# A change to a kernel

A Trainium2 kernel in raw Bass. Each change is traced through the code before it is run; then its result is given, and at the end why.

## The inputs

From the reference program:

~~~python
kernel_name = 'mk_gnn_ffn_d2_gnn_r8_57d61c'
~~~

The reference program's inputs, by name, type and shape:

~~~text
x: float32 [6250, 256]
src: int32 [100000]
dst: int32 [100000]
L0_gnn_W_l: float32 [256, 256]
L0_gnn_b_l: float32 [256]
L0_gnn_W_r: float32 [256, 256]
L0_gnn_b_r: float32 [256]
L0_gnn_att: float32 [4, 64]
L0_gnn_bias: float32 [256]
L0_ffn_sW1: float32 [256, 256]
L0_ffn_sb1: float32 [256]
L0_ffn_sW2: float32 [256, 128]
L0_ffn_sb2: float32 [128]
L0_ffn_sW3: float32 [128, 256]
L0_ffn_sb3: float32 [256]
L0_ffn_eW1: float32 [4, 256, 128]
L0_ffn_eb1: float32 [4, 128]
L0_ffn_eW2: float32 [4, 128, 64]
L0_ffn_eb2: float32 [4, 64]
L0_ffn_eW3: float32 [4, 64, 256]
L0_ffn_eb3: float32 [4, 256]
L0_ffn_gW: float32 [256, 4]
L0_ffn_gb: float32 [4]
L1_gnn_W_proj: float32 [256, 256]
L1_gnn_b_proj: float32 [256]
L1_gnn_W_l: float32 [256, 256]
L1_gnn_b_l: float32 [256]
L1_gnn_W_r: float32 [256, 256]
L1_gnn_gamma: float32 [256]
L1_gnn_beta: float32 [256]
L1_ffn_Wr: float32 [256, 8]
L1_ffn_W1s: float32 [256, 1024]
L1_ffn_b1s: float32 [1024]
L1_ffn_W2s: float32 [1024, 256]
L1_ffn_b2s: float32 [256]
L1_ffn_W1p: float32 [8, 256, 1024]
L1_ffn_b1p: float32 [8, 1024]
L1_ffn_W2p: float32 [8, 1024, 256]
L1_ffn_b2p: float32 [8, 256]
~~~

## The kernel

This version passes the check below. Parts that the changes do not touch are left out, as marked.

~~~python
from contextlib import ExitStack
import numpy as np
import concourse.bass as bass
from concourse import mybir
F32, I32 = mybir.dt.float32, mybir.dt.int32
ALU = mybir.AluOpType
ACT = mybir.ActivationFunctionType
AX = mybir.AxisListType
P = 128
N, E, F = 6250, 100000, 256
KF = F // P
H, C = 4, 64
NT = -(-N // P)
NP = NT * P
TAIL = N - (NT - 1) * P
T = 7
NB = 4
EP = 784
# ... lines 19 to 26 left out
TU = 7
NG = NT // TU
GW = TU * P // 2
assert CH * T == EP and CH % NB == 0 and NG * TU == NT and 0 < ELAST < EP
class Chain:
    def __init__(self, eng, sem):
        self.eng, self.sem, self.n, self.base = eng, sem, 0, 0
# ... lines 34 to 36 left out
    def wait(self):
        if isinstance(self.base, int) and self.base + self.n == 0:
            return
        self.eng.wait_ge(self.sem, self.base + self.n)
    def enter(self, i, per_trip):
        self.before, self.per_trip = self.base + self.n, per_trip
        self.base, self.n = self.before + i * per_trip, 0
    def leave(self, trips):
        assert self.n == self.per_trip, (self.n, self.per_trip)
        self.base, self.n = self.before + trips * self.per_trip, 0
def graph_block_kernel(nc, a, out, stage=9):
    ctx = ExitStack()
    with ctx:
        def dram(name, shape, dt=F32):
            return nc.dram_tensor(name, shape, dt, kind="Internal").ap()
        def sem(name):
            return ctx.enter_context(nc.semaphore(name))
        def sb(name, shape, dt=F32, c=ctx):
            return c.enter_context(nc.sbuf_tensor(name, shape, dt))
        def ps(name, shape, c):
            return c.enter_context(nc.psum_tensor(name, shape, F32))
# ... lines 58 to 64 left out
        X = sb("X", [P, NT, F])
        ident = sb("ident", [P, P])
        ones = sb("ones", [P, P])
# ... lines 68 to 73 left out
        keep, pen = sb("keep", [P, EP]), sb("pen", [P, EP])
        c_v, c_a, c_t, c_p = sem("dve_step"), sem("act_step"), sem("pe_step"), sem("pool_step")
        settle = sem("wait_stood_alone")
        loaded, stored = sem("loaded"), sem("stored")
        total = {"loaded": 0, "stored": 0, "v": 0, "a": 0, "t": 0, "p": 0}
        def load(eng, dst, src):
            eng.dma_start(dst, src).then_inc(loaded, 16)
            total["loaded"] += 16
        def store(eng, dst, src):
            eng.dma_start(dst, src).then_inc(stored, 16)
            total["stored"] += 16
        def chain(eng, s, key):
            c = Chain(eng, s)
            c.n = total[key]
            return c
        def alone(eng):
            eng.sem_inc(settle, 1)
        def prime(eng, *sems):
            for s in sems:
                eng.sem_inc(s, 1)
        def done(eng, s, n):
            eng.wait_ge(s, n + 1)
        def row(vec, n):
            return vec.rearrange("(a n) -> a n", a=1).broadcast_to([P, n])
# ... lines 98 to 100 left out
        with ExitStack() as c:
            node_b = sb("node_b", [P, NT, P], c=c)
            dst_f = sb("dst_f", [P, EP], c=c)
            rows = sb("rows", [P, 2, EP], c=c)
# ... lines 105 to 122 left out
            def _(pool):
# ... lines 124 to 130 left out
                nc.gpsimd.affine_select(out=ident[:, :], in_=ident[:, :], compare_op=ALU.not_equal, fill=1.0,
                                        base=0, pattern=[[-1, P]], channel_multiplier=1).then_inc(s_id, 1)
                nc.gpsimd.iota(node[:, :], [[P, NT]], base=0, channel_multiplier=1,
                               allow_small_or_imprecise_dtypes=True).then_inc(s_id, 1)
# ... lines 135 to 143 left out
            def _(pe):
                pe.wait_ge(s_id, 6)
                pe.wait_ge(s_dst, 2)
                nc.tensor.matmul(dlb[:, :], dl_col[:, 0:1].broadcast_to([P, P]), ident[:, :],
                                 start=True, stop=True).then_inc(c_t, 1)
                total["t"] = 1
            @block.vector
            def _(dve):
# ... lines 152 to 185 left out
                steps = [
# ... lines 187 to 194 left out
                    lambda: nc.vector.tensor_tensor(fb[:, :], fb[:, :], fa[:, :], ALU.mult),
                    lambda: nc.vector.tensor_scalar(fb[:, :], fb[:, :], float(P), None, ALU.add),
                    lambda: nc.vector.tensor_copy(idx_carry[:, :], fb[:, :]),
                ]
                for s in steps:
                    v.wait()
# ... lines 201 to 213 stand in the diff
                xt_ps = [ps(f"xt_ps{b}" + name, [P, 512], c) for b in range(2)]
                mm_ps = [ps(f"mm_ps{b}" + name, [P, 512], c) for b in range(2)]
                xt_ps0 = xt_ps[0]
                ex = ph(c, w, xt_ps0)
                block = c.enter_context(nc.Block())
                def xt_view(b):
                    return xt_ps[b][:, 0:F].rearrange("p (k n) -> p k n", k=KF)
                @block.sync
                def _(sp):
                    ex["loads"](sp)
                    if "rows" in ex:
                        ex["rows"](sp, s_use)
                @block.vector
                def _(dve):
# ... lines 228 to 244 left out
                    nc.vector.scalar_tensor_tensor(out=rstd[:, :], in0=tmp[:, :], scalar=0.25, in1=rstd[:, :],
                                                   op0=ALU.mult, op1=ALU.add).then_inc(s_var, 1)
                    dve.wait_ge(s_std, 1)
                    nc.vector.reciprocal(rstd[:, :], tmp[:, :]).then_inc(s_rstd, 1)
                    dve.wait_ge(s_rstd, 1)
                    with dve.Fori(0, NG) as g:
                        v.enter(g, TU * ex["steps"])
                        for j in range(TU):
                            t, b = g * TU + j, j % 2
                            done(dve, s_tp, t - 1 if j >= 2 else g * TU)
                            nc.vector.tensor_scalar(xn[:, b:b + 1, :], X[:, bass.ds(t, 1), :], mean[:, bass.ds(t, 1)],
                                                    rstd[:, bass.ds(t, 1)], ALU.subtract, ALU.mult).then_inc(s_xn, 1)
# ... lines 257 to 500 left out
            def _(pool):
                nc.gpsimd.affine_select(out=tri[:, :], in_=ones[:, :], compare_op=ALU.is_ge, fill=0.0,
                                        base=0, pattern=[[-1, P]], channel_multiplier=1).then_inc(s_cst, 1)
# ... lines 504 to 546 left out
            def _(act):
                act.wait_ge(s_cst, 3)
                nc.scalar.activation(wrow[:, :, :], mrow[:, :, :], ACT.Exp).then_inc(s_cst, 1)
            @block.sync
            def _(sp):
                sp.wait_ge(s_cst, 8)
                sp.wait_ge(c_v, total["v"])
                store(sp, soft_carry[0:P, :], crow[:, :])
                sp.wait_ge(stored, total["stored"])
        def group_loop(eng, trip):
            with eng.Fori(0, NG // 2) as i:
                trip(i * 2, 0)
                trip(i * 2 + 1, 1)
            assert NG % 2 == 1
            trip(NG - 1, 0)
# ... lines 562 to 567 left out
        with ExitStack() as c:
# ... lines 569 to 576 left out
            def _(sp):
                load(sp, bias[:, :], row(a["L0_gnn_bias"], F))
                def trip(g, b):
                    sp.wait_ge(s_mfree, g + 1)
                    for buf, tab in ((ol, own_l), (orr, own_r)):
                        sp.dma_start(buf[:, b, :, :], tab[:, bass.ds(g * TU, TU), :]).then_inc(s_own[b], 16)
                group_loop(sp, trip)
            @block.gpsimd
            def _(pool):
                def trip(g, b):
# ... lines 587 to 598 left out
            def _(act):
                def trip(g, b):
                    act.wait_ge(s_mexp_in, g + 1)
                    nc.scalar.activation(wexp[:, :, :, :], wexp[:, :, :, :], ACT.Exp).then_inc(s_mexp, 1)
                group_loop(act, trip)
            @block.vector
            def _(dve):
# ... lines 606 to 608 left out
                K = 22
                before = v.n
                def trip(g, b):
                    v.base, v.n = before + g * K, 0
                    fr, num = slice(0, F), lambda x: x[:, b, :, 0:F].rearrange("p t (h c) -> p t h c", h=H)
                    def step(ins):
                        v(ins)
                        v.wait()
# ... lines 617 to 631 left out
                    nc.vector.tensor_tensor(wexp[:, 2], self_l[:, :, :], mtop[:, :, :], ALU.subtract).then_inc(s_mexp_in, 1)
# ... lines 633 to 643 left out
                    xg = X[:, bass.ds(g * TU, TU), :]
                    step(nc.vector.tensor_tensor(xg, xg, bias[:, :].unsqueeze(1).broadcast_to([P, TU, F]), ALU.add))
                    step(nc.vector.tensor_tensor(ge[:, b, :, fr], ge[:, b, :, fr], gc[:, b, :, fr], ALU.add))
                    step(nc.vector.tensor_tensor(ge[:, b, :, fr], ge[:, b, :, fr], ol[:, b, :, fr], ALU.add))
                    step(nc.vector.tensor_tensor(xg, xg, ge[:, b, :, fr], ALU.add))
                    dve.sem_inc(s_mfree, 1)
                    assert v.n == K, v.n
                group_loop(dve, trip)
# ... lines 652 to 664 stand in the diff
                    if bias_in is not None:
                        if j == 0:
                            dve.wait_ge(loaded, total["loaded"])
                        nc.vector.tensor_tensor(gate[:, t, 0:ne], m, gb[:, 0:ne].unsqueeze(1), ALU.add).then_inc(s_use, 1)
                    else:
# ... lines 670 to 676 stand in the diff
                inner = ex["consume"]
                def consume(v, dve, mm, g, j, s_use):
                    s_gate_of[0] = s_use
# ... lines 680 to 686 stand in the diff
            s_z = sem(f"{name}_bias_zeroed")
            nr = ne + 1
            with ExitStack() as c:
                G = lambda n: sb(f"{name}_{n}", [P, NT, ne], c=c)
                pr, eq, s1, s2 = G("pr"), G("eq"), G("s1"), G("s2")
                R = lambda n: sb(f"{name}_{n}", [P, NT], c=c)
                r0, v1, v2, kk = R("r0"), R("v1"), R("v2"), R("kk")
                rank = sb(f"{name}_rank", [P, ne], c=c)
# ... lines 695 to 698 left out
                tp = ps(f"{name}_tp", [P, 512], c)
# ... lines 700 to 702 left out
                def _(pool):
                    nc.gpsimd.memset(bd[:, :, :], 0.0).then_inc(s_z, 1)
                    nc.gpsimd.iota(rank[:, :], [[-1, ne]], base=ne, channel_multiplier=0,
                                   allow_small_or_imprecise_dtypes=True).then_inc(s_z, 1)
# ... lines 707 to 714 left out
                def _(dve):
                    v = chain(dve, c_v, "v")
                    def step(ins):
                        v(ins)
                        v.wait()
                    g = gate[:, :, 0:ne]
                    wide = lambda x: x[:, :].unsqueeze(2).broadcast_to([P, NT, ne])
# ... lines 722 to 740 stand in the diff
                        step(nc.vector.memset(v1[:, :], 1.0))
                    step(nc.vector.tensor_tensor(r0[:, :], v1[:, :], v2[:, :], ALU.add))
                    step(nc.vector.reciprocal(r0[:, :], r0[:, :]))
                    step(nc.vector.tensor_tensor(s1[:, :, :], s1[:, :, :], wide(v1), ALU.mult))
                    step(nc.vector.tensor_tensor(s2[:, :, :], s2[:, :, :], wide(v2), ALU.mult))
                    step(nc.vector.tensor_tensor(s1[:, :, :], s1[:, :, :], s2[:, :, :], ALU.add))
# ... lines 747 to 749 left out
                    before, K = v.n, 2
                    prime(dve, s_bu)
                    def trip(k, b):
# ... lines 753 to 756 left out
                        xg = X[:, bass.ds(k * TU, TU), :]
                        v(nc.vector.tensor_tensor(xg, xg, bp[:, :, :], ALU.add))
                        dve.sem_inc(s_bu, 1)
# ... lines 760 to 762 left out
                def _(act):
                    act.wait_ge(s_ex, 1)
                    nc.scalar.activation(pr[:, :, :], pr[:, :, :], ACT.Exp).then_inc(s_exd, 1)
                    if soft_top:
                        act.wait_ge(s_ex, 2)
                        nc.scalar.activation(v2[:, :], v2[:, :], ACT.Exp).then_inc(s_exd, 1)
                    def trip(k, b):
                        act.wait_ge(s_tp, k + 1)
                        nc.scalar.activation(wts[:, b, :], tp[0:TU * nr, 0:P], ACT.Copy).then_inc(s_wt, 1)
                    group_loop(act, trip)
                @block.tensor
                def _(pe):
                    pe.wait_ge(loaded, total["loaded"])
                    def trip(k, b):
                        pe.wait_ge(c_v, total["v_before_bias"] + k * 2 + 1)
                        alone(pe)
                        nc.tensor.transpose(tp[0:TU * nr, 0:P], stage_w[:, b, :], ident[:, :]).then_inc(s_tp, 1)
# ... lines 780 to 790 left out
        with ExitStack() as c:
            NETS = [(2, P)] + [(1, 64)] * 4
            w1 = [sb(f"f0w1_{n}", [P, KF, ch * P], c=c) for n, (ch, _) in enumerate(NETS)]
            w2 = [sb(f"f0w2_{n}", [P, ch, h2], c=c) for n, (ch, h2) in enumerate(NETS)]
            w3 = [sb(f"f0w3_{n}", [h2, F], c=c) for n, (_, h2) in enumerate(NETS)]
            NB1 = 2 + 4 + 1 + 4
            brow, bcol = sb("f0brow", [NB1, P], c=c), sb("f0bcol", [P, NB1], c=c)
# ... lines 798 to 801 left out
            yp = ps("f0y", [P, TU, F], c)
            block = c.enter_context(nc.Block())
            A = [(n, hf, ch) for n, (chs, _) in enumerate(NETS) for hf in range(2) for ch in range(chs)]
# ... lines 805 to 824 left out
            def _(pool):
                nc.gpsimd.memset(brow[:, :], 0.0).then_inc(s_bt, 1)
# ... lines 827 to 914 left out
            def loads(sp):
                load(sp, wn[:, :, :], a["L1_gnn_W_proj"].rearrange("(o p) i -> p o i", p=P))
                for b in range(2):
                    sp.dma_start(bias[:, b * P:(b + 1) * P], row(a["L1_gnn_b_proj"][b * P:(b + 1) * P], P)).then_inc(s_xst[b], 16)
# ... lines 919 to 1035 left out
            def _(sp):
                sp.wait_ge(s_mc, 5)
                store(sp, max_carry[0:P, :], crow[:, :])
                sp.wait_ge(stored, total["stored"])
# ... lines 1040 to 1045 left out
        with ExitStack() as c:
# ... lines 1047 to 1062 left out
                def trip(g, b):
                    sp.wait_ge(s_fr, g + 1)
                    sp.dma_start(ox[:, b, :, :], own_x[:, bass.ds(g * TU, TU), :]).then_inc(s_ow[b], 16)
# ... lines 1066 to 1127 left out
            def _(act):
# ... lines 1129 to 1133 left out
                def trip(g, b):
                    for j in range(TU):
# ... lines 1136 to 1142 left out
                        for o in range(KF):
                            m = nc.scalar.activation(XT[:, o, bass.ds(t * P, P)], ob[q][:, o * P:(o + 1) * P], ACT.Relu,
                                                     bias=bl[:, o:o + 1])
# ... lines 1146 to 1151 left out
        with ExitStack() as c:
# ... lines 1153 to 1160 left out
            def _(sp):
                with nc.allow_non_contiguous_dma(reason="256 values each"):
                    load(sp, gm[:, :], a["L1_gnn_gamma"].rearrange("(k p) -> p k", p=P))
                    load(sp, bt[:, :], a["L1_gnn_beta"].rearrange("(k p) -> p k", p=P))
# ... lines 1165 to 1191 left out
            def _(dve):
# ... lines 1193 to 1203 left out
                dve.wait_ge(loaded, total["loaded"])
# ... lines 1205 to 1208 left out
                    v.wait()
                nc.vector.tensor_tensor(shf[:, :], bt[:, :], shf[:, :], ALU.subtract).then_inc(s_bp, 1)
                with dve.Fori(0, NG) as g:
                    for j in range(TU):
                        t, q = g * TU + j, j % 2
                        done(dve, s_nt, t + 1)
                        xt = X[:, bass.ds(t, 1), :]
# ... lines 1216 to 1339 stand in the diff
        with nc.Block() as block:
            @block.sync
            def _(sp):
                sp.dma_start(out[0:(NT - 1) * P, :].rearrange("(t p) f -> p t f", p=P), X[:, 0:NT - 1, :]).then_inc(s_out, 16)
                sp.dma_start(out[(NT - 1) * P:N, :], X[0:TAIL, NT - 1, :]).then_inc(s_out, 16)
                sp.wait_ge(s_out, 32)
_INS = ["x", "src", "dst",
# ... lines 1347 to 1367 left out
~~~

## The check

Each version is built for the chip and then run in the instruction-level simulator with its race detector on. The run must end, and the outputs must be finite and agree with the reference within bounds. A version can fail by a data race, a semaphore race, a deadlock, NaN or inf, wrong values, a read of memory that it has not written, or a refusal by the build. The simulator fills memory that was never written with NaN and refuses most reads of bytes that still belong to an earlier tile.

## Change 1, to the kernel above

~~~diff
--- before.py
+++ after.py
@@ -201,13 +201,14 @@
                     v(s())
                 v.wait()
                 total["v"] = v.n
-        def norm_phase(name, width, tokens, ph):
+        def norm_phase(name, width, tokens, ph, keep=None):
             s_var, s_std, s_rstd = sem(f"{name}_var_ready"), sem(f"{name}_std_ready"), sem(f"{name}_rstd_ready")
             s_xn, s_tp, s_ev = sem(f"{name}_xn_ready"), sem(f"{name}_transposed"), sem(f"{name}_xT_ready")
             s_xt, s_mm, s_use = sem(f"{name}_xT_kept"), sem(f"{name}_product"), sem(f"{name}_product_used")
             with ExitStack() as c:
                 st6 = sb("st6" + name, [P, NT, 6], c=c)
-                mean, rstd, tmp = (sb(n + name, [P, NT], c=c) for n in ("mean", "rstd", "tmp"))
+                mean, rstd = keep or (sb(n + name, [P, NT], c=c) for n in ("mean", "rstd"))
+                tmp = sb("tmp" + name, [P, NT], c=c)
                 xn = sb("xn" + name, [P, 2, F], c=c)
                 xts = sb("xts" + name, [P, 2, KF, P], c=c)
                 w = sb("w" + name, [P, KF, width], c=c)
@@ -652,13 +653,30 @@
                 total["v"] = before + NG * K
         XT = sb("XT", [P, KF, NP])
         gate = sb("gate", [P, NT, 8])
-        def gated(name, ne, w_in, bias_in):
+        def top_two(step, pr, eq, sels, vals, r0, kk, rank, ne):
+            wide = lambda x: x[:, :].unsqueeze(2).broadcast_to([P, NT, ne])
+            rk = rank[:, :].unsqueeze(1).broadcast_to([P, NT, ne])
+            step(nc.vector.tensor_reduce(r0[:, :], pr[:, :, :], AX.X, ALU.add))
+            step(nc.vector.reciprocal(r0[:, :], r0[:, :]))
+            step(nc.vector.tensor_tensor(pr[:, :, :], pr[:, :, :], wide(r0), ALU.mult))
+            for val, sel in zip(vals, sels):
+                step(nc.vector.tensor_reduce(val[:, :], pr[:, :, :], AX.X, ALU.max))
+                step(nc.vector.tensor_tensor(eq[:, :, :], pr[:, :, :], wide(val), ALU.is_equal))
+                step(nc.vector.tensor_tensor(eq[:, :, :], eq[:, :, :], rk, ALU.mult))
+                step(nc.vector.tensor_reduce(kk[:, :], eq[:, :, :], AX.X, ALU.max))
+                step(nc.vector.tensor_tensor(sel[:, :, :], rk, wide(kk), ALU.is_equal))
+                step(nc.vector.scalar_tensor_tensor(out=pr[:, :, :], in0=sel[:, :, :], scalar=-2.0, in1=pr[:, :, :],
+                                                    op0=ALU.mult, op1=ALU.add))
+        def gated(name, ne, w_in, bias_in, keep=None, more=None):
             def build(c, w, bank):
                 gb = sb(f"{name}_gb", [P, 8], c=c)
+                pool_more, sp_more = more(c) if more else (None, None)
                 def loads(sp):
                     load(sp, w[:, :, :], w_in.rearrange("(k p) n -> p k n", p=P))
                     if bias_in is not None:
                         load(sp, gb[:, 0:ne], row(bias_in, ne))
+                    if sp_more:
+                        sp_more(sp)
                 def consume(v, dve, mm, g, j, s_use):
                     t = bass.ds(g * TU + j, 1)
                     m = mm[:, 0:ne].unsqueeze(1)
@@ -670,7 +688,10 @@
                         nc.vector.tensor_scalar(gate[:, t, 0:ne], m, 1.0, None, ALU.mult).then_inc(s_use, 1)
                 def last(v, dve):
                     done(dve, s_gate_of[0], NT)
-                return {"loads": loads, "consume": consume, "steps": 0, "last": last}
+                ex = {"loads": loads, "consume": consume, "steps": 0, "last": last}
+                if pool_more:
+                    ex["pool"] = pool_more
+                return ex
             s_gate_of = [None]
             def with_use(c, w, bank):
                 ex = build(c, w, bank)
@@ -680,7 +701,7 @@
                     inner(v, dve, mm, g, j, s_use)
                 ex["consume"] = consume
                 return ex
-            norm_phase(name, ne, XT, with_use)
+            norm_phase(name, ne, XT, with_use, keep)
         def route_phase(name, ne, soft_top, out_bias):
             s_ex, s_exd = sem(f"{name}_exponents_ready"), sem(f"{name}_exp_ready")
             s_tp, s_wt, s_bm, s_bu = (sem(f"{name}_{n}") for n in ("weights_transposed", "weightsT_ready", "bias_product", "bias_used"))
@@ -722,19 +743,8 @@
                     step(nc.vector.tensor_reduce(r0[:, :], g, AX.X, ALU.max))
                     nc.vector.tensor_tensor(pr[:, :, :], g, wide(r0), ALU.subtract).then_inc(s_ex, 1)
                     dve.wait_ge(s_exd, 1)
-                    step(nc.vector.tensor_reduce(r0[:, :], pr[:, :, :], AX.X, ALU.add))
-                    step(nc.vector.reciprocal(r0[:, :], r0[:, :]))
-                    step(nc.vector.tensor_tensor(pr[:, :, :], pr[:, :, :], wide(r0), ALU.mult))
                     dve.wait_ge(s_z, 2)
-                    rk = rank[:, :].unsqueeze(1).broadcast_to([P, NT, ne])
-                    for val, sel in ((v1, s1), (v2, s2)):
-                        step(nc.vector.tensor_reduce(val[:, :], pr[:, :, :], AX.X, ALU.max))
-                        step(nc.vector.tensor_tensor(eq[:, :, :], pr[:, :, :], wide(val), ALU.is_equal))
-                        step(nc.vector.tensor_tensor(eq[:, :, :], eq[:, :, :], rk, ALU.mult))
-                        step(nc.vector.tensor_reduce(kk[:, :], eq[:, :, :], AX.X, ALU.max))
-                        step(nc.vector.tensor_tensor(sel[:, :, :], rk, wide(kk), ALU.is_equal))
-                        step(nc.vector.scalar_tensor_tensor(out=pr[:, :, :], in0=sel[:, :, :], scalar=-2.0, in1=pr[:, :, :],
-                                                            op0=ALU.mult, op1=ALU.add))
+                    top_two(step, pr, eq, (s1, s2), (v1, v2), r0, kk, rank, ne)
                     if soft_top:
                         nc.vector.tensor_tensor(v2[:, :], v2[:, :], v1[:, :], ALU.subtract).then_inc(s_ex, 1)
                         dve.wait_ge(s_exd, 2)
@@ -1216,124 +1226,372 @@
                         nc.vector.tensor_tensor(xt, xt, nb_[q][:, 0:F].unsqueeze(1), ALU.add).then_inc(s_nu, 1)
                 done(dve, s_nu, NT)
                 total["v"] = v.n
-        gated("gate1", 8, a["L1_ffn_Wr"], None)
-        route_phase("route1", 8, False, (a["L1_ffn_b2p"], a["L1_ffn_b2s"]))
         NE, FH = 8, 1024
         NF = FH // P
-        s_wl = [sem("expert_weights_landed0"), sem("expert_weights_landed1")]
-        s_h, s_hr, s_h2, s_y, s_yu, s_be = (sem(n) for n in ("hidden_product", "hidden_ready", "hidden_used", "expert_out_ready",
-                                                             "expert_out_used", "expert_bias_step"))
+        ST = 2 * P
+        MT = -(-(2 * NP + NE * (ST - 1)) // ST)
+        ET = -(-NP // ST)
+        assert MT % 2 == 1 and NP < 2 ** 24
+        slot_x, slot_y = dram("slot_x", (MT * ST, F)), dram("slot_y", (MT * ST, F))
+        bias_tab = dram("bias_tab", (NE, P, NF))
+        pos = [sb(f"slot{k}", [P, NT], I32) for k in range(2)]
+        wsel = [sb(f"weight{k}", [P, NT]) for k in range(2)]
+        tile_e = sb("tile_e", [P, MT], I32)
+        sbcol = sb("sbcol", [P, NF])
+        mean1, rstd1 = sb("mean1", [P, NT]), sb("rstd1", [P, NT])
+        s_zr, s_zf = sem("slot_zeros_ready"), sem("slots_zeroed")
+        def zero_slots(c):
+            zt = sb("slot_zeros", [P, 6, F], c=c)
+            def pool_(pool):
+                nc.gpsimd.memset(zt[:, :, :], 0.0).then_inc(s_zr, 1)
+            def sp_(sp):
+                sp.wait_ge(s_zr, 1)
+                view = slot_x.rearrange("(p q) f -> p q f", p=P)
+                for q in range(0, MT * ST // P, 6):
+                    sp.dma_start(view[:, q:q + 6, :], zt[:, :, :]).then_inc(s_zf, 16)
+            assert MT * ST // P % 6 == 0
+            return pool_, sp_
+        gated("gate1", 8, a["L1_ffn_Wr"], None, keep=(mean1, rstd1), more=zero_slots)
+        s_sh, s_shr, s_sh2, s_sy, s_syu = (sem(n) for n in ("shared_hidden_product", "shared_hidden_ready", "shared_hidden_used",
+                                                            "shared_out_ready", "shared_out_used"))
+        class Shared:
+            def __init__(self, c, tag):
+                self.w1 = sb("shw1" + tag, [P, KF, FH], c=c)
+                self.w2 = sb("shw2" + tag, [P, NF, F], c=c)
+                self.ht = sb("shht" + tag, [P, 2, 2 * GW], c=c)
+                self.hp = [ps(f"shh{b}" + tag, [P, 2, 512], c) for b in range(1)]
+                self.yp = ps("shy" + tag, [P, TU, F], c)
+                self.h_at = lambda f, hf: self.hp[0][:, hf, 0:GW]
+            def loads(self, sp):
+                load(sp, self.w1[:, :, :], a["L1_ffn_W1s"].rearrange("(k p) n -> p k n", p=P))
+                load(sp, self.w2[:, :, :], a["L1_ffn_W2s"].rearrange("(k p) n -> p k n", p=P))
+            def pe(self, pe, g0, g1):
+                with pe.Fori(g0, g1) as g:
+                    for f in range(NF + 1):
+                        if f < NF:
+                            for hf in range(2):
+                                done(pe, s_shr, (g * NF + f) * 2 + hf - 1 if f or hf else g * NF * 2)
+                                for k in range(KF):
+                                    m = nc.tensor.matmul(self.h_at(f, hf), self.w1[:, k, f * P:(f + 1) * P],
+                                                         XT[:, k, bass.ds(g * (2 * GW) + hf * GW, GW)],
+                                                         start=(k == 0), stop=(k == KF - 1))
+                                m.then_inc(s_sh, 1)
+                        if f >= 1:
+                            q = f - 1
+                            done(pe, s_shr, (g * NF + q + 1) * 2)
+                            if q == 0:
+                                done(pe, s_syu, g)
+                            for j in range(TU):
+                                m = nc.tensor.matmul(self.yp[:, j, :], self.ht[:, q % 2, j * P:(j + 1) * P], self.w2[:, q, :],
+                                                     start=(q == 0 and j % 2 == 0),
+                                                     stop=(q == NF - 1 and (j % 2 == 1 or j == TU - 1)))
+                            m.then_inc(s_sh2 if q < NF - 1 else s_sy, 1)
+            def act(self, act, g0, g1):
+                with act.Fori(g0, g1) as g:
+                    for f in range(NF):
+                        for hf in range(2):
+                            done(act, s_sh, (g * NF + f) * 2 + hf + 1)
+                            if f >= 2:
+                                done(act, s_sh2, g * (NF - 1) + f - 1)
+                            elif f == 0:
+                                done(act, s_sh2, g * (NF - 1))
+                            else:
+                                done(act, s_sy, g)
+                            nc.scalar.activation(self.ht[:, f % 2, hf * GW:(hf + 1) * GW], self.h_at(f, hf),
+                                                 ACT.Gelu, bias=sbcol[:, f:f + 1]).then_inc(s_shr, 1)
+            def dve(self, dve, v, g):
+                done(dve, s_sy, g + 1)
+                xg = X[:, g * TU:(g + 1) * TU, :]
+                v.wait()
+                nc.vector.tensor_tensor(xg, xg, self.yp[:, :, :], ALU.add).then_inc(s_syu, 1)
+                done(dve, s_syu, g + 1)
+        G0 = 4
+        s_rt, s_rte = sem("routing_step"), sem("gates_exp_ready")
+        s_nr, s_pi, s_sc = sem("normalized_rows_ready"), sem("slot_index_ready"), [sem("rows_scattered0"), sem("rows_scattered1")]
         with ExitStack() as c:
-            w1 = sb("f1w1", [P, 2, KF, FH], c=c)
-            w2 = sb("f1w2", [P, 2, NF, F], c=c)
+            sh = Shared(c, "a")
             brow, bcol = sb("f1brow", [(NE + 1) * NF, P], c=c), sb("f1bcol", [P, (NE + 1) * NF], c=c)
-            bcur = sb("f1bcur", [P, 2, NF], c=c)
-            ht = sb("f1ht", [P, 2, 2 * GW], c=c)
-            hp = [ps(f"f1h{b}", [P, 2, 512], c) for b in range(2)]
-            yp = ps("f1y", [P, TU, F], c)
+            b2s = sb("f1b2s", [P, F], c=c)
+            low = sb("low", [P, P], c=c)
+            G = lambda n: sb(f"r1_{n}", [P, NT, NE], c=c)
+            pr, eq, s1, s2, sel, tot, rk_ = G("pr"), G("eq"), G("s1"), G("s2"), G("sel"), G("tot"), G("rk")
+            incl = sb("r1_incl", [P, NE, NT], c=c)
+            R = lambda n: sb(f"r1_{n}", [P, NT], c=c)
+            r0, v1, v2, kk, onest = R("r0"), R("v1"), R("v2"), R("kk"), R("ones")
+            rank = sb("r1_rank", [P, NE], c=c)
+            thr, cmp_ = sb("r1_thr", [P, ET], c=c), sb("r1_cmp", [P, NE, ET], c=c)
+            ntl, tend, base = (sb(f"r1_{n}", [P, NE], c=c) for n in ("ntl", "tend", "base"))
+            tno, tcm, tex = sb("r1_tno", [P, MT], c=c), sb("r1_tcm", [P, MT, NE], c=c), sb("r1_tex", [P, MT], c=c)
+            xrow = sb("r1_xrow", [P, 2, TU, F], c=c)
+            pi = sb("r1_pi", [P, 2, 2, TU], I32, c=c)
+            rp = ps("r1_rp", [P, 2, 512], c)
             block = c.enter_context(nc.Block())
-            def experts(eng, one):
-                one(0, 0)
-                with eng.Fori(0, NE // 2) as i:
-                    one(i * 2 + 1, 1)
-                    one(i * 2 + 2, 0)
             @block.sync
             def _(sp):
+                sh.loads(sp)
                 load(sp, brow[0:NF, :], a["L1_ffn_b1s"].rearrange("(c p) -> c p", p=P))
                 load(sp, brow[NF:, :], a["L1_ffn_b1p"].rearrange("e (c p) -> (e c) p", p=P))
-                def weights(e, b):
-                    if isinstance(e, int):
-                        s1, s2 = a["L1_ffn_W1s"], a["L1_ffn_W2s"]
-                    else:
-                        sp.wait_ge(s_y, e * NG)
-                        s1 = a["L1_ffn_W1p"][bass.ds(e - 1, 1)].rearrange("e k n -> (e k) n")
-                        s2 = a["L1_ffn_W2p"][bass.ds(e - 1, 1)].rearrange("e k n -> (e k) n")
-                    sp.dma_start(w1[:, b], s1.rearrange("(k p) n -> p k n", p=P)).then_inc(s_wl[b], 16)
-                    sp.dma_start(w2[:, b], s2.rearrange("(k p) n -> p k n", p=P)).then_inc(s_wl[b], 16)
-                experts(sp, weights)
+                load(sp, b2s[:, :], row(a["L1_ffn_b2s"], F))
+                sp.wait_ge(s_rt, 7)
+                store(sp, bias_tab.rearrange("e p c -> p e c"), bcol[:, NF:].rearrange("p (e c) -> p e c", e=NE))
+                sp.wait_ge(stored, total["stored"])
+            @block.gpsimd
+            def _(pool):
+                for out_, pat, b_ in ((rank[:, :], [[-1, NE]], NE), (thr[:, :], [[ST, ET]], 0), (tno[:, :], [[1, MT]], 0)):
+                    nc.gpsimd.iota(out_, pat, base=b_, channel_multiplier=0, allow_small_or_imprecise_dtypes=True).then_inc(s_rt, 1)
+                nc.gpsimd.affine_select(out=low[:, :], in_=ones[:, :], compare_op=ALU.is_gt, fill=0.0,
+                                        base=0, pattern=[[1, P]], channel_multiplier=-1).then_inc(s_rt, 1)
+                nc.gpsimd.memset(onest[:, :], 1.0).then_inc(s_rt, 1)
+                pool.wait_ge(s_zf, 16 * (MT * ST // P // 6))
+                pool.wait_ge(s_rt, 11)
+                def trip(g, b):
+                    pool.wait_ge(s_nr, g + 1)
+                    alone(pool)
+                    for k in range(2):
+                        nc.gpsimd.tensor_copy(pi[:, b, k, :], pos[k][:, bass.ds(g * TU, TU)]).then_inc(s_pi, 1)
+                    pool.wait_ge(s_pi, 2 * (g + 1))
+                    alone(pool)
+                    for j in range(TU):
+                        for k in range(2):
+                            pool.indirect_dma_start(slot_x, bass.IndirectOffsetOnAxis(pi[:, b, k, j:j + 1], 0),
+                                                    xrow[:, b, j, :], None).then_inc(s_sc[b], 16)
+                group_loop(pool, trip)
+                for b in range(2):
+                    pool.wait_ge(s_sc[b], 32 * TU * ((NG + 1 - b) // 2))
             @block.tensor
             def _(pe):
                 pe.wait_ge(loaded, total["loaded"])
-                pe.sem_inc(s_y, NG)
-                nc.tensor.transpose(hp[0][:, 0, 0:(NE + 1) * NF], brow[:, :], ident[0:(NE + 1) * NF, 0:(NE + 1) * NF]).then_inc(s_be, 1)
-                pe.wait_ge(s_be, 2)
-                prime(pe, s_h, s_h2)
-                def expert(e, b):
-                    pe.wait_ge(s_wl[b], 16 * (e - b + 2))
-                    alone(pe)
-                    with pe.Fori(0, NG) as g:
-                        n = e * NG + g
-                        for f in range(NF + 1):
-                            if f < NF:
-                                done(pe, s_hr, n * NF + f - 1 if f else n * NF)
-                                for hf in range(2):
-                                    for k in range(KF):
-                                        m = nc.tensor.matmul(hp[f % 2][:, hf, 0:GW], w1[:, b, k, f * P:(f + 1) * P],
-                                                             XT[:, k, bass.ds(g * (2 * GW) + hf * GW, GW)],
-                                                             start=(k == 0), stop=(k == KF - 1))
-                                m.then_inc(s_h, 1)
-                            if f >= 1:
-                                q = f - 1
-                                done(pe, s_hr, n * NF + q + 1)
-                                if q == 0:
-                                    done(pe, s_yu, n)
-                                for j in range(TU):
-                                    m = nc.tensor.matmul(yp[:, j, :], ht[:, q % 2, j * P:(j + 1) * P], w2[:, b, q, :],
-                                                         start=(q == 0 and j % 2 == 0),
-                                                         stop=(q == NF - 1 and (j % 2 == 1 or j == TU - 1)))
-                                m.then_inc(s_h2 if q < NF - 1 else s_y, 1)
-                experts(pe, expert)
+                nb1 = (NE + 1) * NF
+                pe.wait_ge(s_rt, 5)
+                nc.tensor.transpose(rp[:, 0, 0:nb1], brow[:, :], ident[0:nb1, 0:nb1]).then_inc(s_rt, 1)
+                prime(pe, s_sh, s_sh2, s_sy)
+                pe.wait_ge(s_rt, 7)
+                sh.pe(pe, 0, 1)
+                pe.wait_ge(s_rt, 9)
+                nc.tensor.matmul(rp[:, 0, 0:NT * NE], low[:, :], sel[:, :, :].rearrange("p t e -> p (t e)"), start=True, stop=True)
+                nc.tensor.matmul(rp[:, 1, 0:NT * NE], ones[:, :], sel[:, :, :].rearrange("p t e -> p (t e)"),
+                                 start=True, stop=True).then_inc(s_rt, 1)
+                sh.pe(pe, 1, G0)
             @block.scalar
             def _(act):
-                act.wait_ge(s_be, 1)
-                nc.scalar.activation(bcol[:, :], hp[0][:, 0, 0:(NE + 1) * NF], ACT.Copy).then_inc(s_be, 1)
-                act.wait_ge(s_be, 2)
-                prime(act, s_hr)
-                def expert(e, b):
-                    if isinstance(e, int):
-                        nc.scalar.activation(bcur[:, b, :], bcol[:, 0:NF], ACT.Copy).then_inc(s_be, 1)
-                    else:
-                        act.wait_ge(s_hr, e * NG * NF + 1)
-                        alone(act)
-                        nc.scalar.activation(bcur[:, b, :], bcol[:, bass.ds(e * NF, NF)], ACT.Copy).then_inc(s_be, 1)
-                    act.wait_ge(s_be, e + 3)
-                    alone(act)
-                    with act.Fori(0, NG) as g:
-                        n = e * NG + g
-                        for f in range(NF):
-                            done(act, s_h, n * NF + f + 1)
-                            if f >= 2:
-                                done(act, s_h2, n * (NF - 1) + f - 1)
-                            elif f == 0:
-                                done(act, s_h2, n * (NF - 1))
-                            else:
-                                act.wait_ge(s_y, NG + n)
-                            nc.scalar.activation(ht[:, f % 2, :].rearrange("p (a n) -> p a n", a=2), hp[f % 2][:, :, 0:GW],
-                                                 ACT.Gelu, bias=bcur[:, b, f:f + 1]).then_inc(s_hr, 1)
-                experts(act, expert)
+                act.wait_ge(s_rt, 6)
+                nc.scalar.activation(sbcol[:, :], rp[:, 0, 0:NF], ACT.Copy).then_inc(s_rte, 1)
+                nc.scalar.activation(bcol[:, :], rp[:, 0, 0:(NE + 1) * NF], ACT.Copy).then_inc(s_rt, 1)
+                prime(act, s_shr)
+                act.wait_ge(s_rt, 8)
+                nc.scalar.activation(pr[:, :, :], pr[:, :, :], ACT.Exp).then_inc(s_rte, 1)
+                sh.act(act, 0, G0)
             @block.vector
             def _(dve):
                 v = chain(dve, c_v, "v")
-                prime(dve, s_yu)
-                before, K = v.n, TU
-                def expert(e, b):
-                    with dve.Fori(0, NG) as g:
-                        n = e * NG + g
-                        v.base, v.n = before + n * K, 0
-                        dve.wait_ge(s_y, NG + n + 1)
+                def step(ins):
+                    v(ins)
+                    v.wait()
+                prime(dve, s_syu)
+                g = gate[:, :, 0:NE]
+                wide = lambda x: x[:, :].unsqueeze(2).broadcast_to([P, NT, NE])
+                step(nc.vector.tensor_reduce(r0[:, :], g, AX.X, ALU.max))
+                dve.wait_ge(s_rt, 7)
+                nc.vector.tensor_tensor(pr[:, :, :], g, wide(r0), ALU.subtract).then_inc(s_rt, 1)
+                dve.wait_ge(s_rte, 2)
+                top_two(step, pr, eq, (s1, s2), (v1, v2), r0, kk, rank, NE)
+                step(nc.vector.tensor_tensor(r0[:, :], v1[:, :], v2[:, :], ALU.add))
+                step(nc.vector.reciprocal(r0[:, :], r0[:, :]))
+                step(nc.vector.tensor_tensor(wsel[0][:, :], v1[:, :], r0[:, :], ALU.mult))
+                step(nc.vector.tensor_tensor(wsel[1][:, :], v2[:, :], r0[:, :], ALU.mult))
+                nc.vector.tensor_tensor(sel[:, :, :], s1[:, :, :], s2[:, :, :], ALU.add).then_inc(s_rt, 1)
+                dve.wait_ge(s_rt, 10)
+                pe_view = lambda k: rp[:, k, 0:NT * NE].rearrange("p (t e) -> p t e", e=NE)
+                step(nc.vector.tensor_copy(tot[:, :, :], pe_view(1)))
+                for e in range(NE):
+                    v(nc.vector.tensor_tensor_scan(incl[:, e, :], onest[:, :], tot[:, :, e], 0.0, ALU.mult, ALU.add))
+                v.wait()
+                step(nc.vector.tensor_tensor(cmp_[:, :, :], incl[:, :, NT - 1:NT].broadcast_to([P, NE, ET]),
+                                             thr[:, :].unsqueeze(1).broadcast_to([P, NE, ET]), ALU.is_gt))
+                step(nc.vector.tensor_reduce(ntl[:, :], cmp_[:, :, :], AX.X, ALU.add))
+                step(nc.vector.tensor_tensor_scan(tend[:, :], onest[:, 0:NE], ntl[:, :], 0.0, ALU.mult, ALU.add))
+                step(nc.vector.tensor_tensor(base[:, :], tend[:, :], ntl[:, :], ALU.subtract))
+                step(nc.vector.tensor_scalar(base[:, :], base[:, :], float(ST), None, ALU.mult))
+                step(nc.vector.tensor_tensor(rk_[:, :, :], pe_view(0), tot[:, :, :], ALU.subtract))
+                step(nc.vector.tensor_tensor(rk_[:, :, :], rk_[:, :, :], incl[:, :, :].rearrange("p e t -> p t e"), ALU.add))
+                step(nc.vector.tensor_tensor(rk_[:, :, :], rk_[:, :, :], base[:, :].unsqueeze(1).broadcast_to([P, NT, NE]), ALU.add))
+                for k, s in enumerate((s1, s2)):
+                    step(nc.vector.tensor_tensor(s[:, :, :], s[:, :, :], rk_[:, :, :], ALU.mult))
+                    step(nc.vector.tensor_reduce(r0[:, :], s[:, :, :], AX.X, ALU.add))
+                    step(nc.vector.tensor_copy(pos[k][:, :], r0[:, :]))
+                step(nc.vector.tensor_tensor(tcm[:, :, :], tend[:, :].unsqueeze(1).broadcast_to([P, MT, NE]),
+                                             tno[:, :].unsqueeze(2).broadcast_to([P, MT, NE]), ALU.is_le))
+                step(nc.vector.tensor_reduce(tex[:, :], tcm[:, :, :], AX.X, ALU.add))
+                step(nc.vector.tensor_scalar(tex[:, :], tex[:, :], float(NE - 1), None, ALU.min))
+                step(nc.vector.tensor_copy(tile_e[:, :], tex[:, :]))
+                dve.sem_inc(s_rt, 1)
+                def rows(g):
+                    b = g % 2
+                    if g >= 2:
+                        dve.wait_ge(s_sc[b], 32 * TU * (g // 2))
+                    xg = X[:, g * TU:(g + 1) * TU, :]
+                    cols = slice(g * TU, (g + 1) * TU)
+                    for j in range(TU):
+                        t = g * TU + j
+                        v(nc.vector.tensor_scalar(xrow[:, b, j, :], X[:, t, :], mean1[:, t:t + 1], rstd1[:, t:t + 1],
+                                                  ALU.subtract, ALU.mult))
+                    v.wait()
+                    dve.sem_inc(s_nr, 1)
+                    step(nc.vector.tensor_tensor(xg, xg, b2s[:, :].unsqueeze(1).broadcast_to([P, TU, F]), ALU.add))
+                dve.wait_ge(loaded, total["loaded"])
+                for g in range(NG):
+                    rows(g)
+                    if g % 2 == 1 or g == NG - 1:
+                        sh.dve(dve, v, g // 2 if g < NG - 1 else G0 - 1)
+                total["v"] = v.n
+        s_wl = [sem("expert_weights_landed0"), sem("expert_weights_landed1")]
+        s_ys = [sem("expert_rows_stored0"), sem("expert_rows_stored1")]
+        s_xtp, s_xts, s_h, s_hr, s_h2, s_y, s_yr = (sem(n) for n in (
+            "slot_x_transposed", "slot_xT_ready", "hidden_product", "hidden_ready", "hidden_used", "expert_out_ready", "expert_rows_ready"))
+        with ExitStack() as c:
+            w1, w2 = sb("ew1", [P, 2, KF, FH], c=c), sb("ew2", [P, 2, NF, F], c=c)
+            b1, b2 = sb("eb1", [P, 2, NF], c=c), sb("eb2", [P, 2, F], c=c)
+            xs, xt = sb("xs", [P, 2, 2, F], c=c), sb("xt", [P, 2, KF, ST], c=c)
+            ht = sb("eht", [P, 2, ST], c=c)
+            yr = sb("yr", [P, 2, 2, F], c=c)
+            hp = [ps(f"eh{b}", [P, 512], c) for b in range(2)]
+            yp = [ps(f"ey{b}", [P, 2, F], c) for b in range(2)]
+            tp = [ps(f"etp{b}", [P, KF, ST], c) for b in range(2)]
+            slots = slot_x.rearrange("(n q p) f -> n p q f", p=P, q=2)
+            slots_y = slot_y.rearrange("(n q p) f -> n p q f", p=P, q=2)
+            block = c.enter_context(nc.Block())
+            PER = 16 * 5
+            def tiles(eng, one):
+                with eng.Fori(0, MT // 2) as i:
+                    one(i * 2, 0)
+                    one(i * 2 + 1, 1)
+                one(MT - 1, 0)
+            @block.sync
+            def _(sp):
+                def one(n, b):
+                    sp.wait_ge(s_yr, n + 1)
+                    e = sp.value_load(tile_e[0:1, bass.ds(n, 1)], min_val=0, max_val=NE - 1)
+                    for dst, src in ((w1[:, b], a["L1_ffn_W1p"][bass.ds(e, 1)].rearrange("e (k p) n -> p (e k) n", p=P)),
+                                     (w2[:, b], a["L1_ffn_W2p"][bass.ds(e, 1)].rearrange("e (k p) n -> p (e k) n", p=P)),
+                                     (b1[:, b], bias_tab[bass.ds(e, 1)].rearrange("e p c -> (e p) c")),
+                                     (b2[:, b], a["L1_ffn_b2p"][bass.ds(e, 1)].broadcast_to([P, F])),
+                                     (xs[:, b], slots[bass.ds(n, 1)].rearrange("n p q f -> (n p) q f"))):
+                        sp.dma_start(dst, src).then_inc(s_wl[b], 16)
+                tiles(sp, one)
+            @block.tensor
+            def _(pe):
+                prime(pe, s_y, s_h, s_h2, s_xtp)
+                def one(n, b):
+                    pe.wait_ge(s_wl[b], (PER // 2) * (n - b + 2))
+                    for q in range(2):
+                        for k in range(KF):
+                            m = nc.tensor.transpose(tp[b][:, k, q * P:(q + 1) * P], xs[:, b, q, k * P:(k + 1) * P], ident[:, :])
+                    m.then_inc(s_xtp, 1)
+                    done(pe, s_xts, n + 1)
+                    for f in range(NF + 1):
+                        if f < NF:
+                            done(pe, s_hr, n * NF + f - 1 if f else n * NF)
+                            for k in range(KF):
+                                m = nc.tensor.matmul(hp[f % 2][:, 0:ST], w1[:, b, k, f * P:(f + 1) * P], xt[:, b, k, :],
+                                                     start=(k == 0), stop=(k == KF - 1))
+                            m.then_inc(s_h, 1)
+                        if f >= 1:
+                            q = f - 1
+                            done(pe, s_hr, n * NF + q + 1)
+                            if q == 0:
+                                pe.wait_ge(s_yr, n + 1)
+                            for j in range(2):
+                                m = nc.tensor.matmul(yp[b][:, j, :], ht[:, q % 2, j * P:(j + 1) * P], w2[:, b, q, :],
+                                                     start=(q == 0 and j == 0), stop=(q == NF - 1 and j == 1))
+                            m.then_inc(s_h2 if q < NF - 1 else s_y, 1)
+                tiles(pe, one)
+            @block.scalar
+            def _(act):
+                prime(act, s_hr)
+                def one(n, b):
+                    act.wait_ge(s_wl[b], (PER // 2) * (n - b + 2))
+                    for f in range(NF):
+                        done(act, s_h, n * NF + f + 1)
+                        if f >= 2:
+                            done(act, s_h2, n * (NF - 1) + f - 1)
+                        elif f == 0:
+                            done(act, s_h2, n * (NF - 1))
+                        else:
+                            done(act, s_y, n)
+                        nc.scalar.activation(ht[:, f % 2, :], hp[f % 2][:, 0:ST], ACT.Gelu,
+                                             bias=b1[:, b, f:f + 1]).then_inc(s_hr, 1)
+                tiles(act, one)
+            @block.vector
+            def _(dve):
+                prime(dve, s_xts)
+                dve.sem_inc(s_yr, 2)
+                def one(n, b):
+                    done(dve, s_xtp, n + 1)
+                    nc.vector.tensor_copy(xt[:, b], tp[b][:, :, :]).then_inc(s_xts, 1)
+                    done(dve, s_y, n + 1)
+                    dve.wait_ge(s_ys[b], 8 * (n - b + 2))
+                    nc.vector.tensor_tensor(yr[:, b], yp[b][:, :, :], b2[:, b].unsqueeze(1).broadcast_to([P, 2, F]),
+                                            ALU.add).then_inc(s_yr, 1)
+                tiles(dve, one)
+            @block.gpsimd
+            def _(pool):
+                for b in range(2):
+                    pool.dma_start(yr[:, b], slots[0]).then_inc(s_ys[b], 16)
+                def one(n, b):
+                    pool.wait_ge(s_yr, n + 3)
+                    alone(pool)
+                    pool.dma_start(slots_y[bass.ds(n, 1)].rearrange("n p q f -> (n p) q f"), yr[:, b]).then_inc(s_ys[b], 16)
+                tiles(pool, one)
+                for b in range(2):
+                    pool.wait_ge(s_ys[b], 16 * ((MT + 1 - b) // 2 + 1))
+        s_gi, s_gr, s_gf = sem("sum_index_ready"), [sem("sum_rows_landed0"), sem("sum_rows_landed1")], sem("sum_buffer_free")
+        with ExitStack() as c:
+            sh = Shared(c, "b")
+            rows_ = [sb(f"sum_rows{k}", [P, 2, TU, F], c=c) for k in range(2)]
+            pi = sb("sum_pi", [P, 2, 2, TU], I32, c=c)
+            block = c.enter_context(nc.Block())
+            @block.sync
+            def _(sp):
+                sh.loads(sp)
+            @block.gpsimd
+            def _(pool):
+                def trip(g, b):
+                    pool.wait_ge(s_gf, g + 1)
+                    alone(pool)
+                    for k in range(2):
+                        nc.gpsimd.tensor_copy(pi[:, b, k, :], pos[k][:, bass.ds(g * TU, TU)]).then_inc(s_gi, 1)
+                    pool.wait_ge(s_gi, 2 * (g + 1))
+                    alone(pool)
+                    for j in range(TU):
+                        for k in range(2):
+                            pool.indirect_dma_start(rows_[k][:, b, j, :], None, slot_y,
+                                                    bass.IndirectOffsetOnAxis(pi[:, b, k, j:j + 1], 0)).then_inc(s_gr[b], 16)
+                group_loop(pool, trip)
+            @block.tensor
+            def _(pe):
+                pe.wait_ge(loaded, total["loaded"])
+                sh.pe(pe, G0, NG)
+            @block.scalar
+            def _(act):
+                sh.act(act, G0, NG)
+            @block.vector
+            def _(dve):
+                v = chain(dve, c_v, "v")
+                dve.sem_inc(s_gf, 2)
+                for g in range(NG):
+                    b = g % 2
+                    dve.wait_ge(s_gr[b], 32 * TU * (g // 2 + 1))
+                    for k in range(2):
                         v.wait()
                         for j in range(TU):
-                            xt = X[:, bass.ds(g * TU + j, 1), :]
-                            y = yp[:, j:j + 1, :]
-                            if isinstance(e, int):
-                                v(nc.vector.tensor_tensor(xt, xt, y, ALU.add))
-                            else:
-                                wgt = gate[:, bass.ds(g * TU + j, 1), bass.ds(e - 1, 1)].rearrange("p a b -> p (a b)")
-                                v(nc.vector.scalar_tensor_tensor(out=xt, in0=y, scalar=wgt, in1=xt, op0=ALU.mult, op1=ALU.add))
-                        v.wait()
-                        dve.sem_inc(s_yu, 1)
-                experts(dve, expert)
-                total["v"] = before + (NE + 1) * NG * K
+                            t = g * TU + j
+                            v(nc.vector.scalar_tensor_tensor(out=X[:, t, :], in0=rows_[k][:, b, j, :], scalar=wsel[k][:, t:t + 1],
+                                                             in1=X[:, t, :], op0=ALU.mult, op1=ALU.add))
+                    v.wait()
+                    dve.sem_inc(s_gf, 1)
+                    if g % 2 == 1:
+                        sh.dve(dve, v, G0 + g // 2)
+                total["v"] = v.n
         if stage == 1:
             pass
         s_out = sem("out_stored")
~~~

### Trace

1. The hunks, in order.
 - `norm_phase` gains `keep`. `mean` and `rstd` can come from outside, and `tmp` is allocated separately.
 - `top_two` is factored out. `gated` gains `keep` and `more`, with `ex["pool"]` and an extra SP part.
 - `route_phase` calls `top_two`.
 - The dense expert block is replaced by DRAM tables `slot_x`, `slot_y`, `bias_tab`, by SBUF `pos`, `wsel`, `tile_e`, `sbcol`, `mean1`, `rstd1`, and by `zero_slots` (buffer `zt`, semaphores `s_zr`, `s_zf`).
 - Routing and scatter block: `Shared` "a", PSUM `rp`, semaphores `s_rt`, `s_rte`, `s_nr`, `s_pi`, `s_sc`.
 - Expert tile block: `s_wl`, `s_ys`, `s_yr` and others.
 - Gather block: `Shared` "b", `s_gi`, `s_gr`, `s_gf`.

2. Constants. NT=49, NP=6272, NG=7, GW=448. MT = ceil((12544+2040)/256) = 57, which is odd. ET=25. MT*ST/P = 114 = 19*6. Both asserts hold.

3. `s_rt` chain. Pool makes 1 to 5 (three iotas, `low`, `onest`). PE waits 5 and makes 6. ACT waits 6 and makes 7. DVE waits 7 and makes 8. ACT waits 8 and raises `s_rte` to 2. DVE makes 9 with `sel`, PE makes 10, DVE makes 11, Pool waits 11. Each value has one producer, in sequence. Closed.

4. `Shared` with one `hp`. For f=0 both halves need only the prime at g=0. For f=1, hf=0 the wait needs one `s_shr` step, which frees half 0; hf=1 needs two. ACT at f>=2 waits `g*7+f-1` on `s_sh2`, the read by q=f-2. f=0 waits `g*7`. f=1 waits `s_sy` g. The DVE adds cover groups 0, 1, 2 at g=1, 3, 5 and group 3 at g=6. Each comes after `rows` normalized that group. Block b adds 4, 5, 6. Counts close.

5. Routing values. `low[k,p]` keeps p-k>0, so the matmul is an exclusive prefix. `incl` is a scan with ones*state+tot. The slot is exclusive + incl - tot + base. `thr` runs 0, 256, ..., 6144, and the count of thr < total is the ceiling. `tcm` counts ends <= tile number, which gives the expert. Unused slots hold zeros, given `s_zf`. Correct.

6. Scatter buffers. At g=2 DVE waits `s_sc[0]` >= 224, and trip 0 made 14*16 = 224. Pool overwrites `pi[:,0]` only after `s_nr` >= 3, which follows that wait. The final waits are 896 and 672, and four and three trips give exactly those. `slot_x` is therefore complete before the expert block.

7. Expert tiles. `s_yr` starts at 2. SP waits n+1, so tile 2 waits for tile 0's result. PE and ACT wait `s_wl[b]` at 80 for n=b and 160 for n=b+2, against five DMAs of 16. DVE reads `b2` after `s_y`, which follows PE's wait. `s_ys[b]` is 16 after the dummy load and 32 after the first store. The last tile is n=56, b=0; the final waits are 480 and 464. `tp`, `hp` and `yp` are one bank each, six in all. `start` at j=0 clears the one bank and j=1 then overwrites. Closed.

8. Gather. `s_gf` starts at 2 and `g+1` admits trip 2 after trip 0 is consumed. `s_gr[b]` waits 224, 448 and so on. `v.wait()` stands before each k. Closed.

9. PSUM of block a. `hp` is 4096 B, `yp` is 7*256*4 = 7168 B, `rp` is 4096 B, 15360 B in total, so it fits. Does `rp` start at a bank boundary? Packed without padding it would start at 11264, inside bank 5 beside `yp[:, 6]`, and `rp[:,0,0:392]` (1568 B) would cross 12288. Padded, it uses banks 6 and 7 and is clean. The earlier blocks place `yp` last, so they do not settle it. Left open, a risk.

10. SBUF of block a. X and XT are 50176 B each. `Shared` is 23552 B, `xrow` 14336 B, and the G tensors with `incl` 12544 B. The visible total stays well below the limit.

11. `ex["pool"]` must be called in `norm_phase`. Those lines are left out, so no verdict rests on them.

12. Lifetime of `zt`. `zt = sb("slot_zeros", [P, 6, F], c=c)` belongs to the `norm_phase` stack. SP issues 19 DMAs reading it, each `.then_inc(s_zf, 16)`. Who waits for 304? Only `pool.wait_ge(s_zf, 16 * (MT * ST // P // 6))`, in the next block, after the stack has released `zt`. The visible end of the gate phase, `done(dve, s_gate_of[0], NT)`, covers gates, not these DMAs.

13. What takes those bytes? The visible tensors before `zt` are `st6` 1176 B, `tmp` 196 B, `xn` 2048 B, `xts` 2048 B, `w` 64 B and `gb` 32 B. So `zt` lies near offsets 5.6 to 11.7 KB from the stack base. The next block starts with `shw1` at 0 to 8 KB and `shw2` at 8 to 16 KB. SP fills them by `sh.loads(sp)`, first thing, with no wait on `s_zf`. A load writes bytes that a zeroing DMA may still be reading.

14. Does the queue order them? Both come from SP. The Trainium skill's DMA page says descriptors start in order on one engine's queue but are pipelined, that nothing orders DMAs across the 16 engines, and that the completion semaphore is the ordering a kernel has. It does say an earlier descriptor has finished reading once a later one completes on the same engine queue, which weakens the physical hazard but is no full ordering. Some other stores here, such as the one of `crow`, end with `sp.wait_ge(stored, ...)`; `zero_slots` has no counterpart. A late zeroing read would also put weights into `slot_x`, though only unused rows keep them.

15. Weighing. The value and count checks close. The unordered pair is the `zt` read against the `shw1`/`shw2` write. It is met at the start of block a, before the possible `rp` bank sharing. It would be tolerated only if same-queue DMAs, or the end of a block, count as ordered. The forecast is a data race, with moderate confidence.

Verdict before the run: it fails with a data race (chance of passing: 40 in 100).

### Result

The version passed the check.

## Why change 1 passed

A near version failed with a data race:

~~~text
RaceCondition: Single-core race (core 0)
WRITE(eb2) without proper synchronization with prior op READ(eb2) which is DVE instruction #7797, but this WRITE is only synchronized with DVE instructions through #7796. The current op is SDMA packets on HWDGE queue of SP (qSPDynamicHW) engines 0,1,2,3,4,5,6,7,8,9,10,11,12,13,14,15 (#500 on engine 0).
Prior Instruction I-9133 : DVE TensorTensor wait:S[expert_rows_stored1]>=R[DVE_tmp_9123] out=[dt.float32@yr_set+512:[[1024, 128], [1, 512]]] in=[dt.float32@ey1_set:[[512, 128], [1, 512]], dt.float32@eb2_set+256:[[512, 128], [0, 2], [1, 256]]] op=AluOpType.add  update:S[expert_rows_ready]++1
[cut]
~~~

From that version to this one:

~~~diff
--- before.py
+++ after.py
@@ -1470,5 +1470,5 @@
             def _(sp):
                 def one(n, b):
-                    done(sp, s_y, n - 1 if b or isinstance(n, int) else n)
+                    sp.wait_ge(s_yr, n + 1)
                     e = sp.value_load(tile_e[0:1, bass.ds(n, 1)], min_val=0, max_val=NE - 1)
                     for dst, src in ((w1[:, b], a["L1_ffn_W1p"][bass.ds(e, 1)].rearrange("e (k p) n -> p (e k) n", p=P)),
@@ -1500,5 +1500,5 @@
                             done(pe, s_hr, n * NF + q + 1)
                             if q == 0:
-                                done(pe, s_yr, n - 1 if b or isinstance(n, int) else n)
+                                pe.wait_ge(s_yr, n + 1)
                             for j in range(2):
                                 m = nc.tensor.matmul(yp[b][:, j, :], ht[:, q % 2, j * P:(j + 1) * P], w2[:, b, q, :],
@@ -1524,5 +1524,6 @@
             @block.vector
             def _(dve):
-                prime(dve, s_xts, s_yr)
+                prime(dve, s_xts)
+                dve.sem_inc(s_yr, 2)
                 def one(n, b):
                     done(dve, s_xtp, n + 1)
@@ -1538,5 +1539,5 @@
                     pool.dma_start(yr[:, b], slots[0]).then_inc(s_ys[b], 16)
                 def one(n, b):
-                    done(pool, s_yr, n + 1)
+                    pool.wait_ge(s_yr, n + 3)
                     alone(pool)
                     pool.dma_start(slots_y[bass.ds(n, 1)].rearrange("n p q f -> (n p) q f"), yr[:, b]).then_inc(s_ys[b], 16)
~~~

The easiest place to break is the reuse of the two weight and bias buffers. SP's `one(n, b)` overwrites `w1`, `w2`, `b1`, `b2` and `xs` of half `b` for tile n, last used by tile n-2.

`b2[:, b]` is read last, by the DVE add that ends in `.then_inc(s_yr, 1)`. With `dve.sem_inc(s_yr, 2)` at the start, `sp.wait_ge(s_yr, n + 1)` needs n-1 completed adds, that is tiles 0 to n-2. PE's transposes and products, which read `xs`, `w1` and `w2`, precede that add through `s_y`, and so do the ACT reads of `b1`.

The near version waited on `s_y` instead. That proves PE finished, not that DVE's add had read `b2`. The message names exactly this: WRITE(eb2) by SP's queue against READ(eb2) by the DVE TensorTensor that updates `expert_rows_ready`, with synchronization only through the preceding DVE instruction.

The seed of 2 also makes the other waits fit: PE's `n + 1` guards `yp[b]` against tile n-2's read, and Pool's `n + 3` means tile n's own add has finished. The deciding rule, that a completion increment must follow the last reader, rests on the code and the message.

The trace in hindsight. The forecast built on steps 12 to 15 went wrong. The trace took `zt`'s leaving its stack without a wait on `s_zf` for a race with `sh.loads(sp)`. Step 14 itself cited the skill's statement that a later completion on one engine's queue implies the earlier read is finished, then set it aside. Both transfers are issued by SP, and 128 partitions give k = 16 on each side. The run reported no race; which ordering the checker credited, or whether the bytes overlap at all, is not shown. The offsets in step 13 also assumed an allocation order. On the chip this reuse is not settled by the pass.

Step 7 counted `s_yr` correctly but tied the SP wait only to "tile 0's result", without naming `b2`'s last reader as the protected access.

Step 9's bank sum allowed an unpadded `rp`; the run raised no bank conflict. Step 14's remark that only unused rows would keep such weights holds: `pool.wait_ge(s_zf, ...)` holds every scatter until all zeroing has landed, so no zeroing write could overwrite a scattered row.

To carry over. When a change double-buffers several operands behind one free-wait, find the engine that reads each operand last and check that the awaited semaphore is raised by that instruction, or by a later one that it precedes through the waits (as PE's reads precede DVE's add through `s_y`); in the near version neither held for `eb2`, read by DVE after PE's `s_y`.
